# A change to a kernel

A Trainium2 kernel in raw Bass. Each change is traced through the code before it is run; then its result is given, and at the end why.

## The inputs

The reference program's inputs, by name, type and shape:

~~~text
x: float32 [8, 256, 128]
ctx_1024: float32 [8, 256, 128]
mask_BxS_ik0: int32 [8, 256]
mask_Bx1x1xS2_ff0: float32 [8, 1, 1, 256]
L0_ffn_W1: float32 [512, 128]
L0_ffn_b1: float32 [512]
L0_ffn_W2: float32 [128, 512]
L0_ffn_b2: float32 [128]
L1_xattn_Wq: float32 [128, 1024]
L1_xattn_Wkv: float32 [128, 2048]
L1_xattn_Wout: float32 [1024, 128]
L1_xattn_bout: float32 [128]
L1_ffn_bn_gamma: float32 [128]
L1_ffn_bn_beta: float32 [128]
L1_ffn_w_q: float32 [2048, 128]
L1_ffn_keys_p: float32 [8, 32, 2, 128]
L1_ffn_down: float32 [8192, 128]
L1_ffn_up: float32 [8192, 128]
L2_xattn_Wq: float32 [128, 128]
L2_xattn_bq: float32 [128]
L2_xattn_Wk: float32 [128, 128]
L2_xattn_bk: float32 [128]
L2_xattn_Wv: float32 [128, 128]
L2_xattn_bv: float32 [128]
L2_xattn_Wo: float32 [128, 128]
L2_xattn_bo: float32 [128]
L2_ffn_w_red: float32 [128, 16]
L2_ffn_wg: float32 [8, 16]
L2_ffn_W1: float32 [8, 128, 256]
L2_ffn_b1: float32 [8, 256]
L2_ffn_W2: float32 [8, 256, 128]
L2_ffn_b2: float32 [8, 128]
L3_xattn_Wq: float32 [128, 1024]
L3_xattn_Wk: float32 [128, 1024]
L3_xattn_Wv: float32 [128, 1024]
L3_xattn_Wo: float32 [1024, 128]
L3_ffn_gate_w: float32 [8, 128]
L3_ffn_we_gate: float32 [8, 128, 128]
L3_ffn_we_up: float32 [8, 128, 128]
L3_ffn_we_down: float32 [8, 128, 128]
L3_ffn_ws_gate: float32 [256, 128]
L3_ffn_ws_up: float32 [256, 128]
L3_ffn_ws_down: float32 [128, 256]
~~~

## The kernel

This version passes the check below. Parts that the changes do not touch are left out, as marked.

~~~python
from contextlib import ExitStack
import concourse.bass as bass
from concourse import mybir
from concourse.alu_op_type import AluOpType as ALU
ACT = mybir.ActivationFunctionType
AX = mybir.AxisListType.X
F32 = mybir.dt.float32
BF16 = mybir.dt.bfloat16
I32 = mybir.dt.int32
U32 = mybir.dt.uint32
P = 128
D = 128
BATCH, SEQ = 8, 256
TOKENS = BATCH * SEQ
TILES = TOKENS // P
TPB = SEQ // P
HEADS = 16
PAIRS = HEADS // 2
GROUP = 512
GROUPS = TOKENS // GROUP
TPG = GROUP // P
EPS = 1e-5
PENALTY = 1.0e6
# ... lines 24 to 29 stand in the diff
    layer.rinv, layer.norm, layer.tp, layer.pt, layer.av = c["rinv"], c["norm"], c["tp"], c["pt"], c["av"]
# ... lines 31 to 36 stand in the diff
        self.wide = kind in ("rows", "keys")
        self.causal = not self.wide
        self.scale = 1.0 if self.wide else 8 ** -0.5
        self.slabs = PAIRS if self.wide else 1
        take_counts(self, base)
        self.uses = {part: [u for t in range(PAIRS) for slot in "ABC" for u in self.bank_uses(part, t, slot)]
                     for part in ("first", "loop", "last")}
# ... lines 44 to 49 left out
        fills, drains = base["fill"], base["drain"]
        for part, times in (("pre", 1), ("first", 1), ("loop", BATCH - 2), ("last", 1), ("epi", 1)):
            self.fill0[part], self.drain0[part] = fills, drains
            fills += times * len(self.uses[part])
            drains += times * sum(self.drains_of(u) for u in self.uses[part])
        per = dict(scores=2, exp=2, rawmax=2, negmax=2, rinv=2, norm=2, tp=2, pt=1, av=1)
        self.after = {k: base[k] + v * BATCH * PAIRS for k, v in per.items()}
        self.after.update(
# ... lines 58 to 61 left out
            ctx=base["ctx"] + BATCH, xn=base["xn"] + TPB * BATCH, ln=base["ln"] + BATCH,
            stat=base["stat"] + 7 * BATCH, nat=base["nat"] + (BATCH if kind == "raw" else 0),
            stages=base["stages"] + 1, fill=fills, drain=drains)
    def bank_uses(self, part, t, slot):
        before, after = part != "first", part != "last"
# ... lines 67 to 99 left out
    def drained(self, part, b, use, whole=True):
# ... lines 101 to 103 left out
def known_below(g, n):
    return isinstance(g, int) and g < n
def build(nc, w, out, layers):
    with ExitStack() as ctx:
        def sb(name, shape, dt=F32):
            return ctx.enter_context(nc.sbuf_tensor("sb_" + name, shape, dt))
        def sem(name):
            return ctx.enter_context(nc.semaphore(name))
# ... lines 112 to 114 left out
        ident = sb("ident", [P, P])
# ... lines 116 to 120 left out
        mv = sb("mv", [P, TILES, 2])
# ... lines 122 to 126 left out
        rstd = sb("rstd", [P, TILES])
        ntmp = sb("ntmp", [P, TILES])
        ctxT_in = sb("ctxT_in", [P, SEQ])
        ctxT = sb("ctxT", [P, SEQ])
        xn = sb("xn", [P, TPB, D])
        xnT = sb("xnT", [P, SEQ])
        QT = sb("QT", [P, PAIRS, SEQ])
        KM = sb("KM", [P, PAIRS, 2, SEQ])
        VP = sb("VP", [P, TPB, HEADS, P])
        both = sb("both", [P, 4096])
        PR = both[:, 0:2048].rearrange("p (g i h k) -> p g i h k", g=2, i=TPB, h=2)
        PT = both[:, 2048:4096].rearrange("p (g h i q) -> p g h i q", g=2, h=2, i=TPB)
        rawmax = sb("rawmax", [P, 2, TPB, 2])
        negmax = sb("negmax", [P, 2, TPB, 2])
        rowsum = sb("rowsum", [P, 2, TPB, 2])
        rinv = sb("rinv", [P, 2, TPB, 2])
        OT = sb("OT", [P, PAIRS, SEQ])
# ... lines 144 to 149 stand in the diff
        keymask = xn_all[:].rearrange("p a b -> p (a b)")
        WQ1, WK1, WV1 = (sb(n, [P, 1024]) for n in ("WQ1", "WK1", "WV1"))
        WO1 = sb("WO1", [P, PAIRS, D])
# ... lines 153 to 161 stand in the diff
        rowpen_ready = sem("rowpen_ready")
        masked = sem("masked")
        w_in = [sem(f"w_in{i}") for i in range(8)]
        ctx_in, nat_in = sem("ctx_in"), sem("nat_in")
        out_done = sem("out_done")
        setup_done = sem("setup_done")
        zeros_done = sem("zeros_done")
        stage_done = sem("stage_done")
        stat_step = sem("stat_step")
        seed_ready = sem("seed_ready")
        newton_step = sem("newton_step")
        xn_ready = sem("xn_ready")
        ctx_ready = sem("ctx_ready")
# ... lines 175 to 178 left out
        rinv_ready = sem("rinv_ready")
        probs_ready = sem("probs_ready")
        tp_done = sem("tp_done")
        pt_ready = [sem("pt_ready0"), sem("pt_ready1")]
        av_done = sem("av_done")
        ot_ready = sem("ot_ready")
# ... lines 185 to 190 stand in the diff
            dve.tensor_scalar(veps[:, lo:hi], variance, EPS, None, ALU.add).then_inc(stat_step, 1)
            dve.tensor_scalar(vhalf[:, lo:hi], variance, EPS, -0.5, ALU.add, ALU.mult).then_inc(stat_step, 1)
            dve.wait_ge(stat_step, at + 2)
            dve.tensor_scalar(vbits[:, lo:hi], veps[:, lo:hi].bitcast(U32), 1, None,
                              ALU.logical_shift_right).then_inc(stat_step, 1)
            dve.wait_ge(stat_step, at + 3)
            dve.tensor_scalar(rstd[:, lo:hi].bitcast(I32), vbits[:, lo:hi], -1.0, RSQRT_SEED,
                              ALU.mult, ALU.add).then_inc(seed_ready, 1)
        S = dict(
            x=x, xn_all=xn_all, xnT_all=xnT_all, ident=ident, identB=identB, bank=bank, outT=outT, QT=QT, OT=OT,
            both=both, KM=KM, VP=VP, stats=stats, mv=mv, veps=veps, vbits=vbits, rstd=rstd,
            onesB=onesB, w_in=w_in, const_in=const_in, stat_step=stat_step,
            seed_ready=seed_ready, newton_step=newton_step, xn_ready=xn_ready, stage_done=stage_done,
            setup_done=setup_done, seed=seed, own_wait=own_wait)
        zero = {k: 0 for k in ("scores", "exp", "rawmax", "negmax", "rinv", "norm", "tp", "pt", "av", "ot",
                               "km", "qt", "vc", "ctx", "xn", "ln", "stat", "nat", "stages", "fill", "drain")}
# ... lines 207 to 220 stand in the diff
        ffn = feed_forward(nc, ctx, sb, sem, S, w)
        block = ctx.enter_context(nc.Block())
        layer_of = {k: i for i, k in enumerate(kinds)}
        weights = {"rows": (WQ1, WK1, WV1, WO1), "keys": (WQ3, WK3, WV3, WO3), "bias": (WQ2, WK2, WV2, WO2)}
        @block.sync
        def _(sp):
            sp.dma_start(x[:, 0:TPB, :], w["x"][:, 0:TPB, :]).then_inc(x_in, 16)
            sp.dma_start(ctxT_in[:], ctxT_v[:, 0:SEQ]).then_inc(ctx_in, 16)
# ... lines 229 to 232 left out
            ffn.loads(sp, "ffn0")
            sp.dma_start(rowmask[:], w["rowmask"]).then_inc(rowmask_in, 16)
            layer_weights = (
                ("rows", ((WQ1, "WQ1"), (WK1, "WK1"), (WV1, "WV1"), (WO1, "WO1"), (bo1, "bo1"))),
                ("ffn1", ()),
                ("bias", ((WQ2, "WQ2"), (WK2, "WK2"), (WV2, "WV2"), (WO2, "WO2"), (bq2, "bq2"),
                          (bk2, "bk2"), (bo2, "bo2"), (bv2, "bv2"))),
# ... lines 240 to 246 stand in the diff
                    sp.wait_ge(ffn.lnT_done, 3 * GROUPS)
                    sp.dma_start(keymask, w["keymask"].broadcast_to([P, TOKENS])).then_inc(keymask_in, 16)
                with sp.Fori(0, BATCH - 1) as b:
                    sp.wait_ge(ctx_ready, A.ctx + b + 1)
                    sp.dma_start(ctxT_in[:], ctxT_v[:, bass.ts(b + 1, SEQ)]).then_inc(ctx_in, 16)
                    if A.kind == "raw":
                        sp.wait_ge(vc_ready, A.vc + 2 * b + 2)
                        sp.dma_start(ctxN, ctxN_v[b + 1]).then_inc(nat_in, 16)
                if more:
                    sp.wait_ge(ctx_ready, A.ctx + BATCH)
                    sp.dma_start(ctxT_in[:], ctxT_v[:, 0:SEQ]).then_inc(ctx_in, 16)
                if A is layers_attn[0]:
                    for kind, pairs in layer_weights:
                        if kind.startswith("ffn"):
                            ffn.loads(sp, kind)
                        for dst, name in pairs:
                            sp.dma_start(dst[:], w[name]).then_inc(w_in[layer_of[kind]], 16)
            for kind, pairs in layer_weights:
                sp.wait_ge(w_in[layer_of[kind]], 16 * (len(pairs) or ffn.n_loads(kind)))
            sp.wait_ge(w_in[1], 16 * ffn.n_loads("ffn0"))
            sp.wait_ge(rowmask_in, 16)
            if len(plan) > layer_of["keys"]:
                sp.wait_ge(keymask_in, 16)
# ... lines 270 to 284 left out
        def copy_pt(eng, A, b, t, qt):
            g = PAIRS * b + t
            if not known_below(g, 2):
                eng.wait_ge(av_done, A.av + g - 1)
            eng.wait_ge(tp_done, A.tp + 2 * g + qt + 1)
            kts = qt + 1 if A.causal else TPB
            src = bank[4 + qt][:].rearrange("p (h kt q) -> p h kt q", h=2, kt=TPB)[:, :, 0:kts, :]
            dst = PT[:, t % 2, :, 0:kts, qt * P:(qt + 1) * P]
            if pt_engine(A, qt) == "scalar":
                ins = eng.activation(dst, src, ACT.Copy)
            else:
                ins = eng.tensor_copy(dst, src)
            ins.then_inc(pt_ready[qt], 1)
        def pt_engine(A, qt):
            return "scalar" if A.wide and qt == 1 else "vector"
        def attention_tensor(pe, A):
            WQ, WK, WV, WO = weights.get(A.kind, (None,) * 4)
# ... lines 302 to 370 left out
            def transposes(b, t):
                g = PAIRS * b + t
                for qt in range(TPB):
                    pe.wait_ge(probs_ready, A.norm + 2 * g + qt + 1)
                    if not known_below(g, 1):
                        pe.wait_ge(pt_ready[qt], A.pt + g)
                    for h in range(2):
                        for kt in range(qt + 1 if A.causal else TPB):
                            n = h * TPB + kt
                            last = pe.transpose(bank[4 + qt][:, n * P:(n + 1) * P],
                                                PR[:, t % 2, qt, h, kt * P:(kt + 1) * P], ident[:])
                    last.then_inc(tp_done, 1)
            def weighted(part, b, t):
# ... lines 384 to 395 left out
                if A.wide:
                    for kt in range(TPB):
                        for h in range(2):
                            rows = slice(64 * h, 64 * h + 64)
                            last = pe.matmul(bank[6][rows, 0:SEQ], VP[:, kt, 2 * t + h, rows], PT[:, t % 2, h, kt, :],
                                             start=kt == 0, stop=kt == TPB - 1)
                else:
                    rows = slice(32 * (t // 2), 32 * (t // 2) + 32)
# ... lines 404 to 410 left out
            def step(part, b, t):
                g = PAIRS * b + t
                scores(b, t)
                for use in A.bank_uses(part, t, "A"):
                    put(part, b, use)
                if not known_below(g, 2):
                    weighted(part, b if t >= 2 else b - 1, (t - 2) % PAIRS)
                for use in A.bank_uses(part, t, "B"):
                    put(part, b, use)
                if not known_below(g, 1):
                    transposes(b if t >= 1 else b - 1, (t - 1) % PAIRS)
                for use in A.bank_uses(part, t, "C"):
                    put(part, b, use)
            if A.stages:
                pe.wait_ge(stage_done, A.stages)
            else:
                pe.wait_ge(const_in, 16 * 4)
            if A.kind != "raw":
                n = {"rows": 5, "bias": 8, "keys": 4}[A.kind]
                pe.wait_ge(w_in[layer_of[A.kind]], 16 * n)
            pe.wait_ge(zeros_done, A.zeros)
            for use in A.uses["pre"]:
                put("pre", 0, use)
            pe.wait_ge(drain_done, A.drained("pre", 0, "qk1" if A.wide else A.uses["pre"][-1]))
            for t in range(PAIRS):
                step("first", 0, t)
            with pe.Fori(1, BATCH - 1) as b:
                for t in range(PAIRS):
                    step("loop", b, t)
            for t in range(PAIRS):
                step("last", BATCH - 1, t)
            weighted("last", BATCH - 1, PAIRS - 2)
            transposes(BATCH - 1, PAIRS - 1)
# ... lines 444 to 453 stand in the diff
        def attention_scalar(act, A):
            def take(part, b, use):
                if use not in ("ln", "q", "k", "out") and not use.startswith("qk"):
                    return
                act.wait_ge(fill_done, A.fills(part, b, use))
                shared = home(A, part, use)
                if use == "ln":
# ... lines 461 to 463 left out
                    act.activation(dst, shared[:, 0:SEQ], ACT.Copy).then_inc(drain_done, 1)
                elif use == "q":
                    if part != "pre":
                        act.wait_ge(qt_ready, A.qt + b + 1)
                    act.activation(qT_next, shared[:, 0:SEQ], ACT.Identity, bias=bq2[:]).then_inc(drain_done, 1)
                elif use == "k":
                    if part != "pre":
                        act.wait_ge(km_ready, A.km + PAIRS * b + PAIRS)
                    act.activation(kT_all, shared[:, 0:SEQ], ACT.Identity, bias=bk2[:]).then_inc(drain_done, 1)
                elif use.startswith("qk"):
                    act.activation(QT[:, int(use[2:]), :], shared[:, 0:SEQ], ACT.Copy,
                                   scale=64 ** -0.5).then_inc(drain_done, 1)
                    for h in range(2):
                        act.activation(KM[64 * h:64 * h + 64, int(use[2:]), h, :],
                                       shared[64 * h:64 * h + 64, SEQ:2 * SEQ], ACT.Copy).then_inc(drain_done, 1)
                elif use == "out":
                    bias = {"rows": bo1, "bias": bo2}.get(A.kind)
                    if bias is None:
                        act.activation(outT[:, 0:SEQ], shared[:, 0:SEQ], ACT.Copy).then_inc(drain_done, 1)
                    else:
                        act.activation(outT[:, 0:SEQ], shared[:, 0:SEQ], ACT.Identity,
                                       bias=bias[:]).then_inc(drain_done, 1)
# ... lines 486 to 499 left out
            def exps(b, t):
                g = PAIRS * b + t
                for qt in range(TPB):
                    act.wait_ge(negmax_ready, A.negmax + 2 * g + qt + 1)
                    if not known_below(g, 2):
                        act.wait_ge(tp_done, A.tp + 2 * g - 4 + qt + 1)
                    keys = P if A.causal and qt == 0 else SEQ
                    s = bank[2 * (t % 2) + qt][:].rearrange("p (h k) -> p h k", h=2)
                    for h in range(2):
                        last = act.activation(PR[:, t % 2, qt, h, 0:keys], s[:, h, 0:keys], ACT.Exp,
                                              bias=negmax[:, t % 2, qt, h:h + 1], scale=A.scale,
                                              accum_out=rowsum[:, t % 2, qt, h:h + 1])
                    last.then_inc(exp_done, 1)
            def heads_out(part, b, t):
                g = PAIRS * b + t
                if not A.wide and t != PAIRS - 1:
                    return
                act.wait_ge(av_done, A.av + g + 1)
                if A.kind == "raw":
                    act.activation(outT[:, 0:SEQ], bank[6][:, 0:SEQ], ACT.Copy).then_inc(ot_ready, 1)
                else:
                    act.activation(OT[:, t if A.wide else 0, :], bank[6][:, 0:SEQ], ACT.Copy).then_inc(ot_ready, 1)
            def step(part, b, t):
# ... lines 523 to 561 left out
            for t in range(PAIRS):
                step("last", BATCH - 1, t)
            for t in (PAIRS - 2, PAIRS - 1):
                if pt_engine(A, 1) == "scalar":
                    copy_pt(act, A, BATCH - 1, t, 1)
                heads_out("last", BATCH - 1, t)
            for use in A.uses["epi"]:
                take("epi", BATCH, use)
# ... lines 570 to 576 stand in the diff
        def norm_stats(dve, A, b):
            base = A.stat + 7 * b
            for i in range(TPB):
                dve.bn_stats(stats[:, i, :], x[:, TPB * b + i, :]).then_inc(stat_step, 1)
            dve.wait_ge(stat_step, base + 2)
            own_wait(dve)
            for i in range(TPB):
                dve.bn_aggr(mv[:, i, :], stats[:, i, :]).then_inc(stat_step, 1)
            dve.wait_ge(stat_step, base + 4)
            seed(dve, mv[:, 0:TPB, 1], 0, TPB, base + 4)
        def take_context(dve, A, b):
            dve.wait_ge(ctx_in, 16 * (A.ctx + b + 1))
            dve.tensor_copy(ctxT[:], ctxT_in[:]).then_inc(ctx_ready, 1)
# ... lines 590 to 592 left out
        def attention_vector(dve, A, following):
            def normalise(b):
                dve.wait_ge(newton_step, LN_CHAIN * (A.ln + b + 1))
                for i in range(TPB):
                    dve.tensor_scalar(xn[:, i, :], x[:, TPB * b + i, :], mv[:, i, 0:1], rstd[:, i:i + 1],
                                      ALU.subtract, ALU.mult).then_inc(xn_ready, 1)
            def take(part, b, use):
# ... lines 600 to 604 left out
                shared = home(A, part, use)
# ... lines 606 to 616 left out
                elif use == "back":
                    xb = x[:, bass.ds(TPB * (b - 1), TPB), :]
                    last = dve.tensor_tensor(xb, shared[:, 0:SEQ].rearrange("p (i d) -> p i d", i=TPB), xb, ALU.add)
# ... lines 620 to 630 left out
            def maxima(b, t):
# ... lines 632 to 647 left out
            def inverses(b, t, qts=range(TPB)):
                g = PAIRS * b + t
                for qt in qts:
                    dve.wait_ge(exp_done, A.exp + 2 * g + qt + 1)
                    dve.reciprocal(rinv[:, t % 2, qt, :], rowsum[:, t % 2, qt, :]).then_inc(rinv_ready, 1)
# ... lines 653 to 705 left out
            if not A.wide:
                dve.wait_ge(drain_done, A.drained("pre", 0, "ln" if A.kind == "raw" else "q"))
                dve.tensor_copy(QT[:, 0, :], qT_next).then_inc(qt_ready, 1)
# ... lines 709 to 720 left out
            if following:
                dve.wait_ge(drain_done, A.drained("last", BATCH - 1, "back"))
                ffn.early_stats(dve, following)
            for use in A.uses["epi"]:
                take("epi", BATCH, use)
            dve.wait_ge(drain_done, A.after["drain"])
            dve.nop().then_inc(stage_done, 1)
        @block.vector
# ... lines 729 to 735 stand in the diff
        def rsqrt(pool, lo, hi, ln, rounds=range(NEWTON)):
            step = LN_CHAIN * ln
            if 0 in rounds:
                pool.wait_ge(seed_ready, ln + 1)
            y, a = rstd[:, lo:hi], ntmp[:, lo:hi]
            for k in rounds:
                if k:
                    pool.wait_ge(newton_step, step + 4 * k)
                pool.tensor_tensor(a, y, y, ALU.mult).then_inc(newton_step, 1)
                pool.wait_ge(newton_step, step + 4 * k + 1)
                pool.tensor_tensor(a, a, vhalf[:, lo:hi], ALU.mult).then_inc(newton_step, 1)
                pool.wait_ge(newton_step, step + 4 * k + 2)
                pool.tensor_tensor(a, a, c15[:, lo:hi], ALU.add).then_inc(newton_step, 1)
                pool.wait_ge(newton_step, step + 4 * k + 3)
                pool.tensor_tensor(y, y, a, ALU.mult).then_inc(newton_step, 1)
        def attention_pool(pool, A):
            def step(part, b, t):
                g = PAIRS * b + t
                for qt in range(TPB):
                    keys = P if A.causal and qt == 0 else SEQ
                    pool.wait_ge(rinv_ready, A.rinv + 2 * g + qt + 1)
                    p = PR[:, t % 2, qt, :, 0:keys]
                    pool.tensor_tensor(p, p, rinv[:, t % 2, qt, :].unsqueeze(2).broadcast_to([P, 2, keys]),
                                       ALU.mult).then_inc(probs_ready, 1)
                if t < NEWTON and part != "last":
                    rsqrt(pool, 0, TPB, A.ln + b + 1, [t])
            if not A.stages:
                pool.memset(c15[:], 1.5).then_inc(zeros_done, 1)
                pool.wait_ge(zeros_done, 1)
                clear(pool, A)
            rsqrt(pool, 0, TPB, A.ln)
            for t in range(PAIRS):
                step("first", 0, t)
            with pool.Fori(1, BATCH - 1) as b:
                for t in range(PAIRS):
                    step("loop", b, t)
            for t in range(PAIRS):
# ... lines 773 to 787 stand in the diff
        take_counts(self, base)
        self.index = int(kind[3:])
        norms = 3 if kind == "ffn1" else 2
        self.after = dict(base, xn=base["xn"] + TILES, ln=base["ln"] + norms,
                          stat=base["stat"] + 2 * TILES + 6 + (GROUPS + 4 if norms == 3 else 0),
                          stages=base["stages"] + 1)
EARLY = TILES - TPB
# ... lines 795 to 799 left out
def feed_forward(nc, ctx, sb, sem, S, w):
    x, xn_all, xnT_all, ident, identB = (S[n] for n in ("x", "xn_all", "xnT_all", "ident", "identB"))
    bank, outT, QT, OT, both, KM, VP = (S[n] for n in ("bank", "outT", "QT", "OT", "both", "KM", "VP"))
    stats, mv, veps, vbits, rstd = (S[n] for n in ("stats", "mv", "veps", "vbits", "rstd"))
    onesB, w_in, const_in = S["onesB"], S["w_in"], S["const_in"]
    stat_step, seed_ready, newton_step, xn_ready = (S[n] for n in ("stat_step", "seed_ready", "newton_step", "xn_ready"))
    stage_done, setup_done = S["stage_done"], S["setup_done"]
# ... lines 807 to 840 left out
    before = sb("before", [P, P], BF16)
# ... lines 842 to 905 left out
    def early_stats(dve, A):
        tile_stats(dve, 0, EARLY, A.stat)
# ... lines 908 to 1121 left out
        def step(first, last_, i, t):
            pool.wait_ge(sims_ready, i + 1)
            s = sims[:, t % 4, :].rearrange("p (h q k) -> p h q k", h=PK_HEADS, q=2)
            for h in range(PK_HEADS):
                if first > 0 or h >= 4:
                    pool.wait_ge(gated_ready, PK_HEADS * i + h - 3)
                dst = pairsum[:, h % 4, :].rearrange("p (i j) -> p i j", i=NK)
                pool.tensor_tensor(dst, s[:, h, 0, :].unsqueeze(2).broadcast_to([P, NK, NK]),
                                   s[:, h, 1, :].unsqueeze(1).broadcast_to([P, NK, NK]), ALU.add)\
                    .then_inc(sum_ready, 1)
# ... lines 1132 to 1177 left out
        def step(first, last_, i, t):
            if last_ > 0:
                choose(i + 1, t + 1)
            if first > 0:
                mix(i - 1, t - 1)
            dve.wait_ge(best_done, PK_HEADS * i + PK_HEADS)
            for h in range(PK_HEADS):
                dve.wait_ge(sig_ready, PK_HEADS * i + h + 1)
                dve.scalar_tensor_tensor(out=gated[:, h % 4, :], in0=pairsum[:, h % 4, :],
                                         scalar=best[:, t % 2, h, TOPK - 1:TOPK], in1=gated[:, h % 4, :],
                                         op0=ALU.is_ge, op1=ALU.mult).then_inc(gated_ready, 1)
                if h == 3 and first > 0:
                    add_tile(i - 1)
# ... lines 1191 to 1249 left out
        for half_ in range(2):
# ... lines 1251 to 1486 left out
    def pool(pool_, A, rsqrt, clear_next):
        rsqrt(pool_, 0, EARLY, A.ln)
        rsqrt(pool_, EARLY, TILES, A.ln + 1)
        pool_.wait_ge(stage_done, A.stages)
        clear_next()
        if A.kind == "ffn1":
            rsqrt(pool_, 0, 1, A.ln + 2)
            pool1(pool_, A)
    F.early_stats = early_stats
# ... lines 1496 to 1512 left out
def lay_out(np, ml_dtypes, **i):
    bf = ml_dtypes.bfloat16
    c = np.ascontiguousarray
    def col(v, n=1):
        return c(v.reshape(n, -1).T)
# ... lines 1518 to 1524 left out
    ctx = i["ctx_1024"]
    wkv = i["L1_xattn_Wkv"]
    a = dict(
        x=c(i["x"].reshape(TILES, P, D).transpose(1, 0, 2)),
        ctxT=c(ctx.reshape(TOKENS, D).T),
        ctx=c(ctx.reshape(BATCH, TPB, P, D).transpose(0, 2, 1, 3)),
        rowmask=c(i["mask_BxS_ik0"].reshape(TILES, P).T),
        keymask=c(i["mask_Bx1x1xS2_ff0"].reshape(1, TOKENS)),
        ident=np.eye(P, dtype=np.float32), identB=np.eye(P, dtype=np.float32).astype(bf),
        triB=c(np.stack([tri, tri], 1).astype(bf)),
        headmask=c((np.arange(P)[:, None] // 8 == np.arange(HEADS)[None, :]).astype(np.float32)),
# ... lines 1536 to 1542 stand in the diff
        downT=c(i["L1_ffn_down"][:NE_USED].T), up=c(i["L1_ffn_up"][:NE_USED].reshape(CHUNKS, P, D).transpose(1, 0, 2)),
        WQ2=c(i["L2_xattn_Wq"].T), WK2=c(i["L2_xattn_Wk"].T), WV2=c(i["L2_xattn_Wv"].T), WO2=c(i["L2_xattn_Wo"].T),
        bq2=col(i["L2_xattn_bq"]), bk2=col(i["L2_xattn_bk"]), bo2=col(i["L2_xattn_bo"]),
        bv2=c(np.broadcast_to(i["L2_xattn_bv"], (P, D))),
        F1=c(i["L2_ffn_W1"].transpose(1, 0, 2)), f1b=c(i["L2_ffn_b1"].reshape(16, P).T),
        F2=c(i["L2_ffn_W2"].reshape(16, P, D).transpose(1, 0, 2)), b2pad=b2pad,
        wredT=c(i["L2_ffn_w_red"].T), wg=c(i["L2_ffn_wg"]),
        sel=sel.astype(bf), iota8=c(np.broadcast_to(np.arange(8, dtype=np.float32), (P, 8))),
        before=(np.arange(P)[:, None] < np.arange(P)[None, :]).astype(bf),
# ... lines 1552 to 1559 left out
~~~

## The check

Each version is built for the chip and then run in the instruction-level simulator with its race detector on. The run must end, and the outputs must be finite and agree with the reference within bounds. A version can fail by a data race, a semaphore race, a deadlock, NaN or inf, wrong values, a read of memory that it has not written, or a refusal by the build. The simulator fills memory that was never written with NaN and refuses most reads of bytes that still belong to an earlier tile. The race detector takes semaphore waits and drains, with what follows from them, as order. Queue order serves between TensorE's matmuls and transposes, except in the row-tile case below; on another engine it does not order a compute instruction's write after an earlier compute instruction's read, whatever the distance. It also counts as data races, when nothing orders them, two engines on one PSUM bank and 32-partition quadrant, reads included; two matmuls from different row tiles of one tiling mode into one bank and quadrant; and two Pool instructions in which different Q7 cores both read or both write the same 16 partitions, the cores being counted from each operand's start partition. A wait on an engine's compute instruction covers its earlier compute instructions. Most reads of SBUF or PSUM bytes last written under another tensor's name are refused, padding included.

## Change 1, to the kernel above

~~~diff
--- before.py
+++ after.py
@@ -24,6 +24,7 @@
 RSQRT_SEED = float(0x5F3759DF)
 NEWTON = 3
 LN_CHAIN = 4 * NEWTON
+WIDE_LOADS = {"rows": 5, "keys": 4}
 LAYERS = ["raw", "ffn0", "rows", "ffn1", "bias", "ffn2", "keys", "ffn3"]
 def take_counts(layer, c):
     layer.scores, layer.exp, layer.rawmax, layer.negmax = c["scores"], c["exp"], c["rawmax"], c["negmax"]
@@ -31,6 +32,27 @@
     layer.ot, layer.km, layer.qt, layer.vc, layer.ctx = c["ot"], c["km"], c["qt"], c["vc"], c["ctx"]
     layer.xn, layer.ln, layer.stat, layer.nat = c["xn"], c["ln"], c["stat"], c["nat"]
     layer.stages = c["stages"]
+class Wide:
+    USES = {"pre": ("ln", "qk0", "qk1", "v0"),
+            "first": ("qk2", "v1", "qk3", "qk4", "qk5", "v2", "qk6", "v3", "qk7", "ln", "qk0", "qk1", "v0"),
+            "loop": ("qk2", "v1", "qk3", "qk4", "qk5", "out", "v2", "qk6", "v3", "qk7", "ln", "qk0", "qk1", "v0"),
+            "last": ("qk2", "v1", "qk3", "qk4", "qk5", "out", "v2", "qk6", "v3", "qk7"),
+            "epi": ("out",)}
+    TIMES = {"pre": 1, "first": 1, "loop": BATCH - 2, "last": 1, "epi": 1}
+    def __init__(self, kind, base, number):
+        self.kind, self.wide, self.number = kind, True, number
+        take_counts(self, base)
+        self.pairs = number * BATCH * PAIRS
+        per_layer = sum(self.TIMES[p] * len(self.USES[p]) for p in self.USES)
+        self.use0, n = {}, number * per_layer
+        for part in ("pre", "first", "loop", "last", "epi"):
+            self.use0[part] = n
+            n += self.TIMES[part] * len(self.USES[part])
+        self.after = dict(base, ctx=base["ctx"] + BATCH, xn=base["xn"] + TPB * BATCH, ln=base["ln"] + BATCH,
+                          stat=base["stat"] + 7 * BATCH, stages=base["stages"] + 1)
+    def before_use(self, part, b, use):
+        n = self.use0[part] + self.USES[part].index(use)
+        return n + (b - 1) * len(self.USES["loop"]) if part == "loop" else n
 class Attention:
     def __init__(self, kind, base):
         self.kind = kind
@@ -144,6 +166,11 @@
         kT_all = OT[:, 1, :]
         qT_next = OT[:, 2, :]
         ctxN = OT[:, 3, :].rearrange("p (i d) -> p i d", i=TPB)
+        QK = KM
+        PRW = both[:].rearrange("p (g h i k) -> p g h i k", g=4, h=2, i=TPB)
+        PTW = QT[:].rearrange("p a b -> p (a b)").rearrange("p (g h i q) -> p g h i q", g=2, h=2, i=TPB)
+        VW = VP[:].rearrange("p a b c -> p (a b c)")[:, 0:2048].rearrange("p (i n) -> p i n", i=TPB)
+        wneg, wsum, winv = (sb(n, [P, 4, 2, TPB]) for n in ("wneg", "wsum", "winv"))
         outT = sb("outT", [P, GROUP])
         rowmask = sb("rowmask", [P, TILES], I32)
         rowpen = sb("rowpen", [P, TILES])
@@ -153,9 +180,11 @@
         WQ3, WK3, WV3 = (sb(n, [P, 1024]) for n in ("WQ3", "WK3", "WV3"))
         WO3 = sb("WO3", [P, PAIRS, D])
         WQ2, WK2, WV2, WO2 = (sb(n, [P, D]) for n in ("WQ2", "WK2", "WV2", "WO2"))
-        bq2, bk2, bo2, bo1 = (sb(n, [P, 1]) for n in ("bq2", "bk2", "bo2", "bo1"))
+        bq2, bk2, bo2 = (sb(n, [P, 1]) for n in ("bq2", "bk2", "bo2"))
+        bo1 = sb("bo1", [P, D])
         bv2 = sb("bv2", [P, D])
-        bank = [ctx.enter_context(nc.psum_tensor(f"bank{i}", [P, GROUP], F32)) for i in range(8)]
+        psum = ctx.enter_context(nc.psum_tensor("bank", [P, 8 * GROUP], F32))
+        bank = [psum[:, i * GROUP:(i + 1) * GROUP] for i in range(8)]
         x_in, x_rest_in = sem("x_in"), sem("x_rest_in")
         const_in = sem("const_in")
         rowmask_in, keymask_in = sem("rowmask_in"), sem("keymask_in")
@@ -185,6 +214,13 @@
         km_ready = sem("km_ready")
         qt_ready = sem("qt_ready")
         vc_ready = sem("vc_ready")
+        wq_ready = sem("wq_ready")
+        w_scores, w_masked, w_neg, w_exp = sem("w_scores"), sem("w_masked"), sem("w_neg"), sem("w_exp")
+        w_inv, w_norm, w_turned = sem("w_inv"), sem("w_norm"), sem("w_turned")
+        w_pt = [sem("w_pt0"), sem("w_pt1")]
+        w_av, w_ot = sem("w_av"), sem("w_ot")
+        w_fill, w_drain = sem("w_fill"), sem("w_drain")
+        biased = sem("biased")
         def own_wait(dve, cell=0):
             dve.memset(scratch[:, cell:cell + 1], 0.0)
         def seed(dve, variance, lo, hi, at):
@@ -207,14 +243,17 @@
         kinds = LAYERS
         plan, now = [], zero
         for kind in kinds[:layers]:
-            plan.append(Attention(kind, now) if not kind.startswith("ffn") else FeedForward(kind, now))
+            if kind.startswith("ffn"):
+                plan.append(FeedForward(kind, now))
+            elif kind in ("rows", "keys"):
+                plan.append(Wide(kind, now, ("rows", "keys").index(kind)))
+            else:
+                plan.append(Attention(kind, now))
             now = plan[-1].after
-        zeros, narrow = 1, 0
+        zeros = 1
         for A in plan:
             if isinstance(A, Attention):
-                A.narrow = narrow
-                narrow += 0 if A.wide else A.after["rawmax"] - A.rawmax
-                zeros += 2 if A.wide else 1
+                zeros += 1
                 A.zeros = zeros
         ctxT_v = w["ctxT"]
         ctxN_v = w["ctx"]
@@ -240,7 +279,7 @@
                 ("ffn2", ()),
                 ("keys", ((WQ3, "WQ3"), (WK3, "WK3"), (WV3, "WV3"), (WO3, "WO3"))),
                 ("ffn3", ()))
-            layers_attn = [A for A in plan if isinstance(A, Attention)]
+            layers_attn = [A for A in plan if not isinstance(A, FeedForward)]
             for A in layers_attn:
                 more = A is not layers_attn[-1]
                 if A.kind == "keys":
@@ -444,10 +483,289 @@
             weighted("last", BATCH - 1, PAIRS - 1)
             for use in A.uses["epi"]:
                 put("epi", BATCH, use)
+        def wide_parts(eng, step):
+            for t in range(PAIRS):
+                step("first", 0, t)
+            with eng.Fori(1, BATCH - 1) as b:
+                for t in range(PAIRS):
+                    step("loop", b, t)
+            for t in range(PAIRS):
+                step("last", BATCH - 1, t)
+        def back_by(b, t, n):
+            return (b, t - n) if t >= n else (b - 1, t - n + PAIRS)
+        def wide_scores(t):
+            return psum[:, (t % 2) * 2 * GROUP:(t % 2 + 1) * 2 * GROUP].rearrange("p (h i k) -> p h i k", h=2, i=TPB)
+        def wide_tensor(pe, A):
+            WQ, WK, WV, WO = weights[A.kind]
+            def pair(b, t):
+                return A.pairs + PAIRS * b + t
+            def put(part, b, use):
+                shared = bank[7]
+                if not known_below(A.before_use(part, b, use), 1):
+                    pe.wait_ge(w_drain, A.before_use(part, b, use))
+                if use == "ln":
+                    nxt = 0 if part == "pre" else b + 1
+                    pe.wait_ge(xn_ready, A.xn + TPB * nxt + TPB)
+                    for i in range(TPB):
+                        last = pe.transpose(shared[:, i * P:(i + 1) * P], xn[:, i, :], ident[:])
+                elif use.startswith("qk"):
+                    j = int(use[2:])
+                    if j == 0:
+                        pe.wait_ge(ctx_ready, A.ctx + (1 if part == "pre" else b + 2))
+                    pe.matmul(shared[:, 0:SEQ], WQ[:, j * P:(j + 1) * P], xnT[:], start=True, stop=True)
+                    last = pe.matmul(shared[:, SEQ:2 * SEQ], WK[:, j * P:(j + 1) * P], ctxT[:],
+                                     start=True, stop=True)
+                elif use.startswith("v"):
+                    half_, kt = int(use[1:]) // 2, int(use[1:]) % 2
+                    last = pe.matmul(shared[:], ctxT[:, kt * P:(kt + 1) * P],
+                                     WV[:, half_ * GROUP:(half_ + 1) * GROUP], start=True, stop=True)
+                else:
+                    pe.wait_ge(w_ot, A.pairs + PAIRS * b)
+                    for i in range(TPB):
+                        for j in range(PAIRS):
+                            last = pe.matmul(shared[:, i * D:(i + 1) * D], OT[:, j, i * P:(i + 1) * P], WO[:, j, :],
+                                             start=(j == 0), stop=(j == PAIRS - 1))
+                last.then_inc(w_fill, 1)
+            def scores(b, t):
+                g = pair(b, t)
+                if not known_below(g, 2):
+                    pe.wait_ge(w_exp, g - 1)
+                s = wide_scores(t)
+                for i in range(TPB):
+                    for h in range(2):
+                        rows = slice(64 * h, 64 * h + 64)
+                        last = pe.matmul(s[:, h, i, :], QK[rows, t, 0, i * P:(i + 1) * P], QK[rows, t, 1, :],
+                                         start=True, stop=True)
+                last.then_inc(w_scores, 1)
+            def transposes(b, t):
+                g = pair(b, t)
+                for i in range(TPB):
+                    pe.wait_ge(w_norm, 2 * g + i + 1)
+                    if not known_below(g, 1):
+                        pe.wait_ge(w_pt[i], g)
+                    for h in range(2):
+                        for kt in range(TPB):
+                            n = h * TPB + kt
+                            last = pe.transpose(bank[4 + i][:, n * P:(n + 1) * P],
+                                                PRW[:, t % 4, h, i, kt * P:(kt + 1) * P], ident[:])
+                    last.then_inc(w_turned, 1)
+            def weighted(b, t):
+                g = pair(b, t)
+                for i in range(TPB):
+                    pe.wait_ge(w_pt[i], g + 1)
+                if not known_below(g, 1):
+                    pe.wait_ge(w_ot, g)
+                if t % 4 == 0:
+                    half_ = t // 4
+                    part = "first" if isinstance(b, int) and b == 0 else "last" if isinstance(b, int) else "loop"
+                    pe.wait_ge(w_drain, A.before_use(part, b, "v3" if half_ else "v1") + 1)
+                for kt in range(TPB):
+                    for h in range(2):
+                        rows = slice(64 * h, 64 * h + 64)
+                        last = pe.matmul(bank[6][rows, 0:SEQ], VW[:, kt, (2 * t + h) * 64:(2 * t + h + 1) * 64],
+                                         PTW[:, t % 2, h, kt, :], start=kt == 0, stop=kt == TPB - 1)
+                last.then_inc(w_av, 1)
+            def step(part, b, t):
+                more, behind = part != "last", part != "first"
+                scores(b, t)
+                if t < 6:
+                    put(part, b, f"qk{t + 2}")
+                elif more:
+                    put(part, b, f"qk{t - 6}")
+                if t == 3 and behind:
+                    put(part, b, "out")
+                if behind or t >= 3:
+                    weighted(*back_by(b, t, 3))
+                if behind or t >= 2:
+                    transposes(*back_by(b, t, 2))
+                if t == 0:
+                    put(part, b, "v1")
+                if t in (3, 4):
+                    put(part, b, f"v{t - 1}")
+                if t == 5 and more:
+                    put(part, b, "ln")
+                if t == 7 and more:
+                    put(part, b, "v0")
+            pe.wait_ge(stage_done, A.stages)
+            pe.wait_ge(w_in[layer_of[A.kind]], 16 * WIDE_LOADS[A.kind])
+            pe.wait_ge(wq_ready, A.number + 1)
+            for use in A.USES["pre"]:
+                put("pre", 0, use)
+            wide_parts(pe, step)
+            last_b = BATCH - 1
+            weighted(last_b, 5)
+            transposes(last_b, 6)
+            weighted(last_b, 6)
+            transposes(last_b, 7)
+            weighted(last_b, 7)
+            put("epi", BATCH, "out")
+        def wide_scalar(act, A):
+            def take(part, b, use):
+                if not use.startswith("qk"):
+                    return
+                act.wait_ge(w_fill, A.before_use(part, b, use) + 1)
+                j = int(use[2:])
+                act.activation(QK[:, j, :, :], bank[7][:].rearrange("p (a n) -> p a n", a=2), ACT.Copy)\
+                   .then_inc(w_drain, 1)
+            def pair(b, t):
+                return A.pairs + PAIRS * b + t
+            def exps(b, t):
+                g = pair(b, t)
+                act.wait_ge(w_neg, g + 1)
+                if not known_below(g, 4):
+                    act.wait_ge(w_turned, 2 * (g - 3))
+                s = wide_scores(t)
+                for i in range(TPB):
+                    for h in range(2):
+                        last = act.activation(PRW[:, t % 4, h, i, :], s[:, h, i, :], ACT.Exp,
+                                              bias=wneg[:, t % 4, h, i:i + 1], accum_out=wsum[:, t % 4, h, i:i + 1])
+                last.then_inc(w_exp, 1)
+            def copy_pt(b, t):
+                g = pair(b, t)
+                if not known_below(g, 2):
+                    act.wait_ge(w_av, g - 1)
+                act.wait_ge(w_turned, 2 * g + 2)
+                act.activation(PTW[:, t % 2, :, :, P:2 * P], bank[5][:].rearrange("p (h i q) -> p h i q", h=2, i=TPB),
+                               ACT.Copy).then_inc(w_pt[1], 1)
+            def heads_out(b, t):
+                act.wait_ge(w_av, pair(b, t) + 1)
+                if t == 0 and not known_below(b, 1):
+                    part = "last" if isinstance(b, int) else "loop"
+                    act.wait_ge(w_fill, A.before_use(part, b, "out") + 1)
+                act.activation(OT[:, t, :], bank[6][:, 0:SEQ], ACT.Copy).then_inc(w_ot, 1)
+            def step(part, b, t):
+                more, behind = part != "last", part != "first"
+                if t < 6:
+                    take(part, b, f"qk{t + 2}")
+                elif more:
+                    take(part, b, f"qk{t - 6}")
+                if behind or t >= 3:
+                    heads_out(*back_by(b, t, 3))
+                if behind or t >= 2:
+                    copy_pt(*back_by(b, t, 2))
+                exps(b, t)
+            act.wait_ge(stage_done, A.stages)
+            for use in A.USES["pre"]:
+                take("pre", 0, use)
+            wide_parts(act, step)
+            last_b = BATCH - 1
+            heads_out(last_b, 5)
+            copy_pt(last_b, 6)
+            heads_out(last_b, 6)
+            copy_pt(last_b, 7)
+            heads_out(last_b, 7)
+        def wide_vector(dve, A, following):
+            def pair(b, t):
+                return A.pairs + PAIRS * b + t
+            def normalise(b):
+                dve.wait_ge(newton_step, LN_CHAIN * (A.ln + b + 1))
+                for i in range(TPB):
+                    dve.tensor_scalar(xn[:, i, :], x[:, TPB * b + i, :], mv[:, i, 0:1], rstd[:, i:i + 1],
+                                      ALU.subtract, ALU.mult).then_inc(xn_ready, 1)
+            def take(part, b, use):
+                dve.wait_ge(w_fill, A.before_use(part, b, use) + 1)
+                if use == "ln":
+                    dve.tensor_copy(xnT[:], bank[7][:, 0:SEQ]).then_inc(w_drain, 1)
+                elif use.startswith("v"):
+                    half_, kt = int(use[1:]) // 2, int(use[1:]) % 2
+                    if part != "pre" and use != "v1":
+                        dve.wait_ge(w_av, A.pairs + PAIRS * b + (4 if use == "v0" else 0))
+                    dve.tensor_copy(VW[:, kt, half_ * GROUP:(half_ + 1) * GROUP], bank[7][:]).then_inc(w_drain, 1)
+                else:
+                    if A.kind == "rows":
+                        dve.wait_ge(biased, b)
+                    xb = x[:, bass.ds(TPB * (b - 1), TPB), :]
+                    dve.tensor_tensor(xb, bank[7][:, 0:SEQ].rearrange("p (i d) -> p i d", i=TPB), xb, ALU.add)\
+                       .then_inc(w_drain, 1)
+            def maxima(b, t):
+                g = pair(b, t)
+                s = wide_scores(t)
+                if A.kind == "rows":
+                    mask = rowpen[:, bass.ds(TPB * b, TPB)].unsqueeze(1).unsqueeze(3).broadcast_to([P, 2, TPB, SEQ])
+                else:
+                    mask = keymask[:, bass.ds(b * SEQ, SEQ)].unsqueeze(1).unsqueeze(1).broadcast_to([P, 2, TPB, SEQ])
+                dve.wait_ge(w_scores, g + 1)
+                dve.tensor_tensor(s, s, mask, ALU.add).then_inc(w_masked, 1)
+                dve.wait_ge(w_masked, g + 1)
+                dve.tensor_reduce(wneg[:, t % 4], s, AX, ALU.max, negate=True).then_inc(w_neg, 1)
+            def inverses(b, t):
+                g = pair(b, t)
+                dve.wait_ge(w_exp, g + 1)
+                dve.reciprocal(winv[:, t % 4], wsum[:, t % 4]).then_inc(w_inv, 1)
+            def copy_pt(b, t):
+                g = pair(b, t)
+                if not known_below(g, 2):
+                    dve.wait_ge(w_av, g - 1)
+                dve.wait_ge(w_turned, 2 * g + 1)
+                dve.tensor_copy(PTW[:, t % 2, :, :, 0:P], bank[4][:].rearrange("p (h i q) -> p h i q", h=2, i=TPB))\
+                   .then_inc(w_pt[0], 1)
+            def step(part, b, t):
+                more, behind = part != "last", part != "first"
+                if behind or t >= 1:
+                    inverses(*back_by(b, t, 1))
+                maxima(b, t)
+                if t == 0 and more:
+                    norm_stats(dve, A, b + 1)
+                if t == 4 and more:
+                    normalise(b + 1)
+                if t == 3 and behind:
+                    take(part, b, "out")
+                if behind or t >= 2:
+                    copy_pt(*back_by(b, t, 2))
+                if t == 0:
+                    take(part, b, "v1")
+                if t in (3, 4):
+                    take(part, b, f"v{t - 1}")
+                if t == 5 and more:
+                    take(part, b, "ln")
+                    take_context(dve, A, b + 1)
+                if t == 7 and more:
+                    take(part, b, "v0")
+            normalise(0)
+            if A.kind == "rows":
+                dve.wait_ge(rowmask_in, 16)
+                dve.tensor_scalar(rowpen[:], rowmask[:], -1.0, PENALTY, ALU.add, ALU.mult).then_inc(rowpen_ready, 1)
+                dve.wait_ge(rowpen_ready, 1)
+                dve.wait_ge(w_in[layer_of[A.kind]], 16 * WIDE_LOADS[A.kind])
+            else:
+                dve.wait_ge(keymask_in, 16)
+            take("pre", 0, "ln")
+            take("pre", 0, "v0")
+            wide_parts(dve, step)
+            last_b = BATCH - 1
+            inverses(last_b, 7)
+            copy_pt(last_b, 6)
+            copy_pt(last_b, 7)
+            if following:
+                ffn.early_stats(dve, following)
+            take("epi", BATCH, "out")
+            dve.wait_ge(w_drain, A.before_use("epi", BATCH, "out") + 1)
+            dve.nop().then_inc(stage_done, 1)
+        def wide_pool(pool, A):
+            def step(part, b, t):
+                g = A.pairs + PAIRS * b + t
+                pool.wait_ge(w_inv, g + 1)
+                for i in range(TPB):
+                    p = PRW[:, t % 4, :, i, :]
+                    pool.tensor_tensor(p, p, winv[:, t % 4, :, i:i + 1].broadcast_to([P, 2, SEQ]),
+                                       ALU.mult).then_inc(w_norm, 1)
+                if t < NEWTON and part != "last":
+                    rsqrt(pool, 0, TPB, A.ln + b + 1, [t])
+                if t == 3 and A.kind == "rows":
+                    pool.wait_ge(xn_ready, A.xn + TPB * b + TPB)
+                    xb = x[:, bass.ds(TPB * b, TPB), :]
+                    pool.tensor_tensor(xb, xb, bo1[:].unsqueeze(1).broadcast_to([P, TPB, D]), ALU.add)\
+                        .then_inc(biased, 1)
+            rsqrt(pool, 0, TPB, A.ln)
+            if A.kind == "rows":
+                pool.wait_ge(w_in[layer_of[A.kind]], 16 * WIDE_LOADS[A.kind])
+            wide_parts(pool, step)
         @block.tensor
         def _(pe):
             for A in plan:
-                if isinstance(A, Attention):
+                if isinstance(A, Wide):
+                    wide_tensor(pe, A)
+                elif isinstance(A, Attention):
                     attention_tensor(pe, A)
                 else:
                     ffn.tensor(pe, A)
@@ -570,7 +888,9 @@
         @block.scalar
         def _(act):
             for A in plan:
-                if isinstance(A, Attention):
+                if isinstance(A, Wide):
+                    wide_scalar(act, A)
+                elif isinstance(A, Attention):
                     attention_scalar(act, A)
                 else:
                     ffn.scalar(act, A)
@@ -729,7 +1049,9 @@
         def _(dve):
             ffn.setup_vector(dve)
             for A, following in zip(plan, plan[1:] + [None]):
-                if isinstance(A, Attention):
+                if isinstance(A, Wide):
+                    wide_vector(dve, A, following)
+                elif isinstance(A, Attention):
                     attention_vector(dve, A, following)
                 else:
                     ffn.vector(dve, A, lambda: following and start_vector(dve, following))
@@ -773,15 +1095,22 @@
                 step("last", BATCH - 1, t)
         def clear(pool, A):
             pool.memset(VP[:], 0.0).then_inc(zeros_done, 1)
+        def ready_next(pool, A):
             if A.wide:
-                pool.memset(KM[:], 0.0).then_inc(zeros_done, 1)
+                wq = weights[A.kind][0]
+                pool.wait_ge(w_in[layer_of[A.kind]], 16 * WIDE_LOADS[A.kind])
+                pool.tensor_scalar(wq[:], wq[:], 64 ** -0.5, 1.0, ALU.mult, ALU.mult).then_inc(wq_ready, 1)
+            else:
+                clear(pool, A)
         @block.gpsimd
         def _(pool):
             for A, following in zip(plan, plan[1:] + [None]):
-                if isinstance(A, Attention):
+                if isinstance(A, Wide):
+                    wide_pool(pool, A)
+                elif isinstance(A, Attention):
                     attention_pool(pool, A)
                 else:
-                    ffn.pool(pool, A, rsqrt, lambda: following and clear(pool, following))
+                    ffn.pool(pool, A, rsqrt, lambda: following and ready_next(pool, following))
 class FeedForward:
     def __init__(self, kind, base):
         self.kind = kind
@@ -1536,7 +1865,7 @@
         W1T=c(i["L0_ffn_W1"].T), b1c=col(i["L0_ffn_b1"], 4), b2c=col(i["L0_ffn_b2"]),
         W2T=c(i["L0_ffn_W2"].T.reshape(4, P, D).transpose(1, 0, 2).reshape(P, 512)),
         WQ1=c(i["L1_xattn_Wq"]), WK1=c(wkv[:, :1024]), WV1=c(wkv[:, 1024:]),
-        WO1=c(i["L1_xattn_Wout"].reshape(PAIRS, P, D).transpose(1, 0, 2)), bo1=col(i["L1_xattn_bout"]),
+        WO1=c(i["L1_xattn_Wout"].reshape(PAIRS, P, D).transpose(1, 0, 2)), bo1=c(np.broadcast_to(i["L1_xattn_bout"], (P, D))),
         gamma=col(i["L1_ffn_bn_gamma"]), beta=col(i["L1_ffn_bn_beta"]),
         WKQ=c(i["L1_ffn_w_q"].reshape(16, P, D).transpose(1, 0, 2)),
         keysT=c(i["L1_ffn_keys_p"].transpose(3, 0, 2, 1).reshape(P, 512)),
~~~

### Trace

1. The hunks in order.
- `WIDE_LOADS`; class `Wide` with use lists for bank 7 and its counts.
- Aliases `QK`=KM, `PRW`=both (4096), `PTW`=QT (2048), `VW`=first 2048 of VP; new `wneg`, `wsum`, `winv`.
- `bo1` becomes [P, D]; PSUM becomes one tensor with eight slices.
- Fifteen semaphores. The plan builds `Wide`; `narrow` goes; `zeros` counts one per `Attention`.
- SP takes every non-FFN layer.
- Five wide engine programs and their dispatch.
- Pool `ready_next` scales WQ in place instead of clearing KM. The host lays `bo1` out broadcast.

2. Bank 7 counts. `USES` has 4, 13, 14, 10 and 1 entries, so a layer has 4+13+6·14+10+1 = 112 uses. The PE loop step order is t0 qk2, v1; t1 qk3; t2 qk4; t3 qk5, out, v2; t4 qk6, v3; t5 qk7, ln; t6 qk0; t7 qk1, v0. This equals the "loop" list; "first" lacks out and "last" lacks the next-batch uses, as listed. Each use gives one `w_fill` and one `w_drain`. Can ACT and DVE increments of `w_drain` stand in for each other? Fill n+1 waits `w_drain >= n`, so the drains are serial. For keys the first put waits 112, the total of rows. No ambiguity, and no two engines are in bank 7 together.

3. Scores. `wide_scores(t)` spans two banks with h stride 512, so head 0 (rows 0-63) writes bank 0 or 2 and head 1 (rows 64-127) bank 1 or 3. Different row tiles never share a bank. The two i blocks use disjoint columns and complete in one start/stop matmul each, so the second bit clear does no harm. Reuse: g waits `w_exp >= g-1`, meaning pair g-2 is done. At g=2 that is 1, pair 0. Correct.

4. Is QK[:, t] drained before scores(b,t)? `scores` itself waits only for `w_exp`. For t=2, qk2 is put at step 0 and v1's put waits for its drain. For t=0, qk0 is put at t6 and qk1's put waits for it; for t=1, qk2's put waits for everything before it. In pre, qk1 waits for qk0 and v0 for qk1. Overwriting: ACT writes QK[:, 0] after `w_fill` of a matmul behind scores(b,0). Closed both ways.

5. Maxima. The add has one PSUM input and one SBUF mask, [P,2,2,256], three free dims. `w_masked` then separates the in-place write from the reduction. `wneg[:, t%4]` is [P,2,2], indexed h,i, as exps read it. Its rewrite at g+4 follows scores(g+4), which waited for exp of g+2. ACT's `wsum` rewrite waits `w_neg g+1`, behind inverses(g-1) on DVE, so the reciprocal of g-4 is finished. `winv` at g follows exps(g), which waited `w_turned >= 2(g-3)`; that transpose waited for Pool's pair g-4. The same wait frees PRW[t%4]: at g=4 it is 2, both increments of pair 0.

6. Transposes and copies. i=0 fills bank 4 and i=1 bank 5; DVE reads bank 4 at `2g+1`, ACT bank 5 at `2g+2`, and PE re-enters at `w_pt[i] >= g`. No bank is shared at once. PTW[t%2] waits `w_av >= g-1`, pair g-2's reads. Columns n=h·2+kt match the h,i,q source view, and the two q halves of PTW are both written before `weighted`.

7. Weighted and V. v0, v1 fill the columns of heads 0-7, v2, v3 those of heads 8-15; `weighted` waits for v1 at t=0 and v3 at t=4, which also covers v0 and v2. Overwriting: v0 of b+1 waits `w_av >= pairs+8b+4`, pairs 0-3. v1 skips a wait, but DVE passed v0's just before. v2 and v3 wait for `pairs+8b`, all of batch b-1. Bank 6 uses output partitions 0-63 and 64-127, different quadrants, with K=128; the next pair waits `w_ot >= g`.

8. OT. "out" at t3 of batch b waits `w_ot >= pairs+8b`; heads_out(b-1,7) runs at ACT step 2. heads_out(b,0), at step 3, waits `w_fill` for out, so OT is not overwritten while being read. OT[:, j, tokens] against WO[:, j, :] gives tokens by D, the layout of x.

9. Deadlock at a middle step, b=3, t=3. ACT drains qk5 first; PE can fill out; DVE does inverses(2), maxima(3), take out; PE goes to weighted(0), whose PT copies were at step 2, then transposes(1), whose norm follows DVE step 2. ACT then gets heads_out(0), copy_pt(1), exps(3). No cycle. At t0, exps(b,0) needs DVE maxima(b,0), which sits before DVE's copy and v1. Tail: PE runs weighted 5, transpose 6, weighted 6, transpose 7, weighted 7; ACT alternates to match; DVE does inverse 7, copy 6, copy 7. All meet.

10. Layer norm. norm_stats(b+1) at t0 overwrites mv after normalise(b) read it on the same engine, which queue order does not cover. The ln transposes wait `xn_ready` and DVE took ln's `w_fill` after that, which orders it; for b=0 it is the pre take. Newton rounds run at Pool t0-t2, the last needing DVE's inverses(2) at t3; normalise waits at t4. Eight chains and 56 `stat_step` per layer match `after`. Batch 0's statistics and context have to come from `start_vector`, whose body is left out; its call from the FFN is unchanged.

11. xnT and ctxT at t5: qk7's matmuls precede the ln fill, DVE waits for that fill before copying, and v3 was put at t4. qk0 at t6 waits for ln's drain and `ctx_ready A.ctx+b+2`. Closed.

12. Bias in x. Pool adds bo1 to batch b at t3 after `xn_ready A.xn+2b+2`, which covers both the statistics and normalise reads. Out of batch b-1 waits `biased >= b`; epi waits 8, and eight increments exist. bo1 was loaded, since Pool waits 80 on w_in at its start.

13. `early_stats` lost its explicit drain wait. It reads tiles 0-13; tiles 12, 13 are written by the out take at last t3. PE's v2 put waits for that `w_drain`, and DVE's v2 take waits for the v2 `w_fill`. The chain orders the write before the read. Batch 7's out touches tiles 14, 15.

14. Removed clear. All of QK and VW is written before reading, so zeros are not needed. For bias, `clear` still zeroes VP after rows' `stage_done`; counts are c15 1, raw 2, bias 3, equal to `A.zeros`. WQ scaling waits for the load and signals `wq_ready`; 1 for rows, 2 for keys. The scale enters before the mask, as with QT formerly. All Pool operands start at partition 0.

15. Build side. SBUF grows by 508+192 bytes. PSUM is 16 KiB, exactly the memory; no matmul output crosses a bank. `A.narrow` could still be named in left-out lines (632-647); those run only for narrow layers now, and the printed lines show no use. How the left-out code applied the masks is likewise not shown; here both are plain adds, rowpen being (mask-1)·1e6. Neither shows a fault.

16. Weighing: no printed line leads to a failure. The riskiest new access is the `early_stats` read of x tiles 12-13 without its own wait, closed by `pe.wait_ge(w_drain, A.before_use(part, b, use))` for v2 with the `w_fill` wait in DVE's take. The remaining risk is in the masks' meaning and the unseen lines. The forecast is that the version passes.

Verdict before the run: it passes the check (chance of passing: 82 in 100).

### Result

The version passed the check.

## Why change 1 passed

A near version deadlocked:

~~~text
DeadlockException: Deadlock detected!
simulate(): machine quiescent with 17 timeline(s) still parked — deadlock:
  Core 0: PE waits for ACT, ACT waits for PE.
  The program has branches, so an instruction said to be still to come may never run.
  Core 0: PE is stuck at I-1240 (Matmult, kernel.py:515): w_drain (Sem155) is 18 and must be >= 19. ACT I-5913 (Activation, kernel.py:610) adds 1 on each pass of its loop, and ACT is stuck in that loop at I-5944; 66 more instructions would add to it.
[cut]
~~~

From that version to this one:

~~~diff
--- before.py
+++ after.py
@@ -606,6 +606,4 @@
                 act.wait_ge(w_fill, A.before_use(part, b, use) + 1)
                 j = int(use[2:])
-                if part != "pre":
-                    act.wait_ge(w_scores, A.pairs + PAIRS * b + (j if j < 2 else 0))
                 act.activation(QK[:, j, :, :], bank[7][:].rearrange("p (a n) -> p a n", a=2), ACT.Copy)\
                    .then_inc(w_drain, 1)
@@ -671,7 +669,6 @@
                 elif use.startswith("v"):
                     half_, kt = int(use[1:]) // 2, int(use[1:]) % 2
-                    if part != "pre":
-                        done = PAIRS * b + (4 if use == "v0" else 0)
-                        dve.wait_ge(w_av, A.pairs + done)
+                    if part != "pre" and use != "v1":
+                        dve.wait_ge(w_av, A.pairs + PAIRS * b + (4 if use == "v0" else 0))
                     dve.tensor_copy(VW[:, kt, half_ * GROUP:(half_ + 1) * GROUP], bank[7][:]).then_inc(w_drain, 1)
                 else:
~~~

The place that could most easily have broken is the recycling of VW's first half across batches, in DVE's `take` for "v1".

In the rows layer, bank 7 uses number 0-3 for pre and 4-16 for first. At b=1, qk2 is use 17, v1 is 18 and qk3 is 19. The near version's "v1" waited for `w_av` >= 8·1 = 8. PE at t=0 has run only `weighted` for pair 5 of batch 0, so `w_av` is 6. Pair 7's `weighted` stands at t=2, behind the qk3 put at t=1, which waits `w_drain` >= 19, v1's own drain. That closes a cycle.

The message gives exactly "w_drain is 18 and must be >= 19". It names ACT, whose activation also adds to `w_drain`, but the drains are serial and use 18 is v1, so the missing increment is DVE's v1 drain. ACT's extra `w_scores` wait for qk2 was 8, already met, so it did not cause this.

The passing line is `if part != "pre" and use != "v1":`. Dropping the wait is safe. v1 overwrites the columns of pairs 0-3, and DVE already waited in the previous batch's v0 for `A.pairs + PAIRS * b + 4`, the end of those reads.

The rule, from the code: a wait must not need work queued behind a put that waits for the same drain.

On a chip. No chip run of this version is shown, and a pass in the simulator leaves that open.

The trace in hindsight. The forecast was right. Step 7 decided the ordering side: "v1 skips a wait, but DVE passed v0's just before" is why the missing wait is no race. The deadlock side was barely traced. Step 9 followed t=3, the exps at t=0 and the tail, and never set v1's drain against the qk3 put at t=1, where the near version stuck. Step 16 ranked `early_stats` as riskiest, which that run does not bear on.

One count is false: step 1 speaks of five wide engine programs, but the diff adds four (`wide_tensor`, `wide_scalar`, `wide_vector`, `wide_pool`), and SP keeps its shared loop. Nothing in the forecast rests on it.

Step 10 left batch 0's statistics and context to `start_vector`, and step 15 left `A.narrow` and the old masks to left-out lines. The pass settles these for the simulator only.

To carry over. When a buffer is refilled through one serial bank, check that the drain's wait needs no work that the producer queues behind its next put, and that this wait or an earlier wait on the same engine covers the old reads.
